# A change to a kernel

A Trainium2 kernel in raw Bass. Each change is traced through the code before it is run; then its result is given, and at the end why.

## The inputs

From the reference program:

~~~python
kernel_name = 'mk_gnn_resnorm_d4_gnn_r8_2a2450'
~~~

The reference program's inputs, by name, type and shape:

~~~text
x: float32 [3750, 128]
src: int32 [123750]
dst: int32 [123750]
edge_attr_10: float32 [123750, 10]
edge_attr_4: float32 [123750, 4]
edge_type_32: int32 [123750]
edge_weight: float32 [123750]
edge_weight1: float32 [123750, 1]
node_vec1: float32 [3750, 1]
L0_gnn_basis1: float32 [8, 128, 128]
L0_gnn_coeff1: float32 [32, 8]
L0_gnn_bias1: float32 [128]
L0_gnn_basis2: float32 [8, 128, 128]
L0_gnn_coeff2: float32 [32, 8]
L0_gnn_bias2: float32 [128]
L1_gnn_weight: float32 [128, 128]
L1_gnn_bias: float32 [128]
L2_gnn_W1: float32 [128, 128]
L2_gnn_as1: float32 [8, 16]
L2_gnn_ad1: float32 [8, 16]
L2_gnn_b1: float32 [128]
L2_gnn_W2: float32 [128, 128]
L2_gnn_as2: float32 [8, 16]
L2_gnn_ad2: float32 [8, 16]
L2_gnn_b2: float32 [128]
L3_gnn_W_sc0: float32 [32, 32]
L3_gnn_W_sc1: float32 [32, 32]
L3_gnn_W_l10: float32 [32, 32]
L3_gnn_W_l11: float32 [32, 32]
L3_gnn_W_l20: float32 [64, 32]
L3_gnn_W_l21: float32 [64, 32]
L3_gnn_W_fc1: float32 [10, 100]
L3_gnn_W_fc2: float32 [100, 128]
~~~

## The kernel

This version passes the check below. Parts that the changes do not touch are left out, as marked.

~~~python
from contextlib import ExitStack, contextmanager
import math
import concourse.bass as bass
from concourse import mybir
F32 = mybir.dt.float32
BF16 = mybir.dt.bfloat16
F16 = mybir.dt.float16
I32 = mybir.dt.int32
U8 = mybir.dt.uint8
ALU = mybir.AluOpType
ACT = mybir.ActivationFunctionType
AX_X = mybir.AxisListType.X
DVE_ENGINE = mybir.EngineType.DVE
ENGINES = {"SP": mybir.EngineType.SP, "ACT": mybir.EngineType.Activation}
P = 128
# ... lines 16 to 20 left out
NPAD = BLKS * P
LAST = N - (BLKS - 1) * P
ACC = NPAD + P
# ... lines 24 to 30 left out
EC = SB * SBATCHES
TAIL = E - (P - 1) * EC
CB = 44
# ... lines 34 to 53 left out
HOTS = 6
# ... lines 55 to 84 left out
    def ps(name, shape, dt):
        return ctx.enter_context(nc.psum_tensor(f"{tag}_{name}", shape, dt))
# ... lines 87 to 91 left out
def setup(env, inp, till_sorted):
    nc = env.nc
    env.ident = env.keep("ident", [P, P], F32)
    env.ident_bf = env.keep("ident_bf", [P, P], BF16)
    env.iota_bf = env.keep("iota_bf", [P, P], BF16)
    env.iota_row = env.keep("iota_row", [P, P], F32)
    env.above = env.keep("above", [P, P], F32)
    env.below = env.keep("below", [P, P], F32)
    env.ones = env.keep("ones", [P, P], F32)
    env.tile_mask = env.keep("tile_mask", [P, SLOT_BUFS], F32)
    env.head_mask = env.keep("head_mask", [P, HEADS], F32)
    env.head_sel = env.keep("head_sel", [P, HEADS], F32)
    env.head_sel_t = env.keep("head_sel_t", [HEADS, P], F32)
    env.head_rows = env.keep("head_rows", [P, P], F32)
    env.tile_sel = env.keep("tile_sel", [P, SLOT_BUFS], F32)
    env.other_tile = env.keep("other_tile", [P, SLOT_BUFS], F32)
    env.first_idx = env.keep("first_idx", [P, FIRSTS], I32)
    env.x = env.keep("x", [P, BLKS + 1, D], F32)
    env.stats = env.keep("stats", [P, BLKS, 6], F32)
    env.mean = env.keep("mean", [P, BLKS], F32)
    env.spread = env.keep("spread", [P, BLKS], F32)
    env.rstd = env.keep("rstd", [P, BLKS], F32)
    env.shift = env.keep("shift", [P, BLKS], F32)
    env.eps = env.keep("eps", [P, 1], F32)
# ... lines 116 to 118 left out
    with ExitStack() as ctx:
        sb, ps = stage_memory(nc, ctx, "setup")
# ... lines 121 to 123 left out
        def _(pool):
# ... lines 125 to 130 left out
            pool.iota(env.iota_row[:, :], pattern=[[1, P]], base=0, channel_multiplier=0,
# ... lines 132 to 149 left out
        def _(dve):
# ... lines 151 to 154 left out
            dve.tensor_copy(env.iota_bf[:, :], env.iota_row[:, :])
# ... lines 156 to 189 left out
        sb, ps = stage_memory(nc, ctx, "sort")
# ... lines 191 to 203 left out
def one_hots(dve, to, values, digits):
    wide = values.rearrange("p (q i) -> p q i", i=4).unsqueeze(2).to_broadcast(list(to.shape))
    return dve.tensor_tensor(to, wide, digits.unsqueeze(1).to_broadcast(list(to.shape)), ALU.is_equal)
def count_edges(env, inp, dst, records, layers, weights_dram, lo_rows, parts):
# ... lines 208 to 211 left out
    batches, quads = EC // CB, CB // 4
# ... lines 213 to 221 left out
    with ExitStack() as ctx:
        sb, ps = stage_memory(nc, ctx, "count")
# ... lines 224 to 231 left out
        hot_low = sb("hot_low", [P, bufs, quads, half_p, 4], F16)
        hot_top = sb("hot_top", [P, bufs, quads, tops, 4], F16)
# ... lines 234 to 248 left out
        turn_ps = ps("turn", [P, 1024], F16)
# ... lines 250 to 252 left out
        s = {n: env.sig(f"count_{n}").sem for n in (
            "tails", "loaded", "mix_loaded", "split", "prepared", "lo_turned", "lo_copied", "lo_stored",
            "above_made", "hot", "counted", "count1_ready", "summed", "attrs_loaded", "attrs_staged", "mixed",
# ... lines 256 to 315 left out
        def _(dve):
# ... lines 317 to 327 left out
            dve.tensor_copy(iota_wide[:, :, :], over_columns(env.iota_row[:, 0:half_p], 4))
# ... lines 329 to 333 left out
            for b in range(batches):
# ... lines 335 to 338 left out
                one_hots(dve, hot_low[:, b % bufs, :, :, :], low[:, now], iota_wide[:, :, :]).then_inc(s["hot"], 1)
# ... lines 340 to 359 left out
        def _(pe):
# ... lines 361 to 367 left out
            for b in range(batches):
                pe.wait_ge(s["hot"], b + 1)
# ... lines 370 to 376 left out
                if b == 1:
                    pe.wait_ge(s["prepared"], 1)
                    for j in range(SB):
                        mm = pe.transpose(turn_ps[0:SBATCHES, j * P:(j + 1) * P], lo[:, j * SBATCHES:(j + 1) * SBATCHES], ident[:, :])
# ... lines 381 to 390 left out
        def _(act):
# ... lines 392 to 398 left out
            act.copy(lo_t[:, :, :].rearrange("r j e -> r (j e)"), turn_ps[0:SBATCHES, :]).then_inc(s["lo_copied"], 1)
# ... lines 400 to 432 left out
def place_edges(env, records, lo_rows, table, parts):
# ... lines 434 to 441 left out
    with ExitStack() as ctx:
        sb, ps = stage_memory(nc, ctx, "place")
# ... lines 444 to 446 left out
        earlier = sb("earlier", [P, 2, SB, P], F16)
# ... lines 448 to 462 left out
        digits, above, lane = fixed[:, 0:P], fixed[:, P:2 * P], fixed[:, 2 * P:2 * P + 1]
        turn_ps = ps("turn", [P, 512], F32)
        s = {n: env.sig(f"place_{n}").sem for n in (
            "hot", "based", "added", "taken_copied", "owned", "rows_ready", "self_written", "x_turned", "x_ready",
# ... lines 467 to 475 left out
        def _(sp):
            def load_lo(b):
                if b >= lo_bufs:
                    sp.wait_ge(s["hot"], b - lo_bufs + 1)
# ... lines 480 to 496 left out
        def _(dve):
            def find_hots(b):
# ... lines 499 to 501 left out
                dve.tensor_tensor(hot_lo[:, j, :, :], over_rows(digits, SB), over_columns(lo[:, now], P), ALU.is_equal)
                dve.tensor_tensor(hot_hi[:, j, :, :], over_rows(digits[:, 0:BLKS], SB), over_columns(hi[:, now], BLKS), ALU.is_equal)
# ... lines 504 to 508 left out
                op.then_inc(s["hot"], 1)
# ... lines 510 to 532 left out
            dve.tensor_copy(digits, env.iota_row[:, :])
# ... lines 534 to 545 left out
        def _(pe):
            def turn_x(blk):
                if blk:
                    pe.wait_ge(s["x_ready"], blk)
                pe.transpose(turn_ps[:, 0:P], env.x[:, blk, :], env.ident[:, :]).then_inc(s["x_turned"], 1)
# ... lines 551 to 557 left out
                          stop=True).then_inc(s["table_made"], 1)
                if c == 0 and blk + 1 < BLKS:
                    turn_x(blk + 1)
            turn_x(0)
            for b in range(SBATCHES):
                j = b % 2
                left = list(table_chunks(b))
                pe.wait_ge(s["hot"], b + 1)
                for k in range(SB):
                    pe.matmul(own[j][:, k, 0:BLKS], earlier[:, j, k, :], hot_hi[:, j, k, :], start=k == 0, stop=True,
                              skip_group_check=True)
                    if k:
                        pe.wait_ge(s["taken_copied"], b * (SB - 1) + k)
                        pe.matmul(own[j][:, k, 0:BLKS], hot_lo_t[:, j, k, :], taken_in[:, k % 2, :], start=False, stop=True,
                                  skip_group_check=True)
                    pe.matmul(taken[j][:, 0:BLKS], hot_lo[:, j, k, :], hot_hi[:, j, k, :], start=k == 0, stop=True,
                              skip_group_check=True).then_inc(s["added"], 1)
                    if left and k in (2, 5):
                        make_table(left.pop(0))
                pe.wait_ge(s["based"], b + 1)
                for k in range(SB):
                    for digit in (high, low):
                        mm = pe.matmul(own[j][:, k, 0:BLKS], hot_lo_t[:, j, k, :], digit[:, j, :], start=False, stop=True,
                                       skip_group_check=True)
                mm.then_inc(s["owned"], 1)
        @block.scalar
        def _(act):
            def keep_x(blk):
                act.wait_ge(s["x_turned"], blk + 1)
                act.copy(x_t[:, blk % 2, :], turn_ps[:, 0:P]).then_inc(s["x_ready"], 1)
            def keep_table(n):
                half, at = n // 4, n % 4 * cols
                act.wait_ge(s["table_made"], n + 1)
                if half >= 3 and n % 4 == 0:
                    act.wait_ge(stored[half % 3], 16 * (half // 3))
                act.copy(made[half % 3][:, at:at + cols], out_ps[n % 2][:, :]).then_inc(s["table_out"], 1)
                if n % chunks == 0 and n // chunks + 1 < BLKS:
                    keep_x(n // chunks + 1)
            keep_x(0)
            for b in range(SBATCHES):
                left = list(table_chunks(b))
                for k in range(1, SB):
                    act.wait_ge(s["added"], b * SB + k)
                    act.copy(taken_in[:, k % 2, :], taken[b % 2][:, 0:BLKS]).then_inc(s["taken_copied"], 1)
                    if left and k in (3, 6):
                        keep_table(left.pop(0))
        @block.gpsimd
        def _(pool):
            for b in range(BLKS):
                m = P if b < BLKS - 1 else LAST
                pool.indirect_dma_start(records, bass.IndirectOffsetOnAxis(ap=node_row[0:m, b:b + 1], axis=0),
                                        node_rec[0:m, b, :], None).then_inc(s["self_written"], 16)
            for b in range(SBATCHES):
                pool.wait_ge(s["rows_ready"], b + 1)
                for k in range(SB):
                    pool.indirect_dma_start(records, bass.IndirectOffsetOnAxis(ap=rows[:, b % row_bufs, k:k + 1], axis=0),
                                            recs[:, b * SB + k, :], None).then_inc(scattered[b % row_bufs], 16)
            pool.wait_ge(s["self_written"], 16 * BLKS)
            for j in range(row_bufs):
                pool.wait_ge(scattered[j], 16 * SB * len(range(j, SBATCHES, row_bufs)))
# ... lines 618 to 623 stand in the diff
        pass
    def pool_at(self, pool, t):
        pass
    LISTS_AT = -1
    def pe_first(self, pe):
        pass
    def pe_at(self, pe, t):
        pass
    def clear(self, dve, acc):
        dve.memset(acc[:, :, :], 0.0)
    def dve_at(self, dve, t):
        pass
def small_tensors(env):
    def keep(name, shape):
        return env.keep(name, shape, F32)
    env.rel_bias = keep("rel_bias", [P, 1])
    env.gcn_w = keep("gcn_w", [P, D])
    env.gcn_bias = keep("gcn_bias", [P, D])
    env.gat_w = [keep(f"gat_w{k}", [P, TABLE_WIDTH]) for k in range(2)]
    env.gat_bias1 = keep("gat_bias1", [P, 1])
    env.gat_bias2 = keep("gat_bias2", [P, D])
    env.attr = keep("attr", [P, BLKS])
    env.wy = keep("wy", [P, D])
    env.w_out = keep("w_out", [P, 4, D])
    env.fc1 = keep("fc1", [8 * LEN, 8, HID])
    env.w2 = keep("w2", [HID, D + 2 * MUL])
class ReloadAndPrepare(Beside):
    WEIGHTS_AT, X_AT, X_STEP = 140, 90, 4
    LISTS_AT = 5 * PIECES
    def __init__(self, env, inp, records, weights_dram, weights, acc):
        self.env, self.inp, self.records, self.weights_dram, self.weights, self.acc = env, inp, records, weights_dram, weights, acc
    def memory(self, sb, ps):
        env = self.env
        self.rec = self.acc[:, 1, 0:3 * PIECE * REC].rearrange("p (j q k) -> p j q k", j=3, k=REC)
        self.dst = sb("dst", [P, FIRSTS * P], F32)
        self.att = sb("att", [P, 2, 2], F32)
        self.per_head = sb("per_head", [P, 2, 2 * HEADS], F32)
        self.w_t = sb("w_t", [P, 2, P], F32)
        self.wy_in = sb("wy_in", [P, D], F32)
        self.w_in = sb("w_in", [P, 4, 4, MUL], F32)
        self.fc2_in = sb("fc2_in", [HID, 4 * MUL], F32)
        self.base_ps = ps("base", [P, 2, 256], F32)
        self.turn_ps = ps("turn", [P, 512], F32)
        self.small_ps = ps("small", [P, 512], F32)
        self.s = {n: env.sig(f"prep_{n}").sem for n in (
# ... lines 669 to 674 stand in the diff
        for c in range(PIECES):
            if c >= 3:
                sp.wait_ge(s["placed"], c - 2)
                sp.wait_ge(s["weighed"], c - 2)
            sp.dma_start(self.rec[:, c % 3, :, :], rows[:, c * PIECE:(c + 1) * PIECE, :]).then_inc(self.got[c % 3], 16)
            if c == 2:
                sp.dma_start(env.rel_bias[:, :], inp["L0_gnn_bias2"].rearrange("(f o) -> f o", o=1)).then_inc(s["big_in"], 16)
        sp.dma_start(self.weights[:, :, :], self.weights_dram.rearrange("r (d f) -> d r f", d=D)).then_inc(s["big_in"], 16)
        def column(name):
            return inp[name].rearrange("h (c o) -> (h c) o", o=1)
        def vectors(m):
            return slice(MUL + m, D, 3)
        whole = (BLKS - 1) * P
        l20, l21 = inp["L3_gnn_W_l20"], inp["L3_gnn_W_l21"]
        wy_in, w_in = self.wy_in, self.w_in
        loads = [(env.gcn_w[:, :], inp["L1_gnn_weight"]), (env.gcn_bias[:, :], inp["L1_gnn_bias"].partition_broadcast(P)),
                 (env.gat_bias1[:, :], inp["L2_gnn_b1"].rearrange("(f o) -> f o", o=1)),
                 (env.gat_bias2[:, :], inp["L2_gnn_b2"].partition_broadcast(P)),
                 (env.attr[:, 0:BLKS - 1], inp["node_vec1"][0:whole, :].rearrange("(b p) o -> p (b o)", p=P)),
                 (env.attr[0:LAST, BLKS - 1:BLKS], inp["node_vec1"][whole:N, :]),
                 (wy_in[0:MUL, 0:MUL], inp["L3_gnn_W_l10"]), (w_in[0:MUL, 0, 0, :], inp["L3_gnn_W_sc0"]),
                 (w_in[0:MUL, 1, 0, :], l20[0:MUL, :]), (self.fc2_in[:, :], inp["L3_gnn_W_fc2"])]
        for k in range(2):
            loads += [(env.gat_w[k][:, 0:D], inp[f"L2_gnn_W{k + 1}"]), (self.att[:, k, 0:1], column(f"L2_gnn_as{k + 1}")),
                      (self.att[:, k, 1:2], column(f"L2_gnn_ad{k + 1}"))]
        for m in range(3):
            lo = MUL + MUL * m
            loads += [(wy_in[vectors(m), lo:lo + MUL], inp["L3_gnn_W_l11"]), (w_in[vectors(m), 0, 1 + m, :], inp["L3_gnn_W_sc1"]),
                      (w_in[lo:lo + MUL, 1, 1 + m, :], l21[MUL:2 * MUL, :]),
                      (w_in[MUL * m:MUL * (m + 1), 2, 1 + m, :], l21[0:MUL, :]),
                      (w_in[MUL * m:MUL * (m + 1), 3, 0, :], l20[MUL:2 * MUL, :])]
        for i in range(8):
            loads.append((env.fc1[LEN * i:LEN * (i + 1), i, :], inp["L3_gnn_W_fc1"]))
        self.small_loads = len(loads)
        sp.wait_ge(s["zeroed"], 1)
        for to, frm in loads:
            sp.dma_start(to, frm, allow_slow_non_contiguous=True).then_inc(s["small_in"], 16)
        sp.wait_ge(s["small_in"], 16 * len(loads))
        sp.wait_ge(s["big_in"], 32)
    def act(self, act):
        env, s = self.env, self.s
        def weigh(c):
            own = slice(c * PIECE, (c + 1) * PIECE)
            act.wait_ge(self.got[c % 3], 16 * (c // 3 + 1))
            act.copy(env.w1[:, own], self.rec[:, c % 3, :, R_W1])
            act.copy(env.w[:, own], self.rec[:, c % 3, :, R_W])
            act.copy(env.start[:, own], self.rec[:, c % 3, :, R_START]).then_inc(s["weighed"], 1)
        for c in range(PIECES):
            weigh(c)
        act.wait_ge(s["big_in"], 32)
        for q in range(-(-NPAD // 512)):
            cols = slice(q * 512, min(NPAD, q * 512 + 512))
            act.wait_ge(s["x_turned"], q + 1)
            act.activation(self.acc[:, 0, cols], self.turn_ps[:, 0:cols.stop - cols.start], ACT.Identity,
                           bias=env.rel_bias[:, 0:1]).then_inc(s["x_kept"], 1)
        act.wait_ge(s["w_turned"], 1)
        act.copy(self.w_t[:, :, :].rearrange("p k d -> p (k d)"), self.small_ps[:, 0:2 * P]).then_inc(s["w_kept"], 1)
        act.wait_ge(s["scored"], 1)
        for k in range(2):
            act.copy(env.gat_w[k][:, D:], self.small_ps[:, 256 + 32 * k:256 + 32 * k + 2 * HEADS])
    def pool_at(self, pool, t):
        if t % PIECE == 0:
            pool.wait_ge(self.s["indexed"], t // PIECE + 1)
    def base(self, pe, c):
        pe.wait_ge(self.s["dst_ready"], c + 1)
        if c >= 2:
            pe.wait_ge(self.s["placed"], c - 1)
        pe.matmul(self.base_ps[:, c % 2, 0:PIECE], self.env.ones[0:1, :], self.dst[0:1, c * PIECE:(c + 1) * PIECE], start=True,
                  stop=True).then_inc(self.s["based"], 1)
    def pe_first(self, pe):
        for c in range(2):
            self.base(pe, c)
    def pe_at(self, pe, t):
        env, s = self.env, self.s
        if t % 5 == 2 and 2 <= t // 5 < PIECES:
            self.base(pe, t // 5)
        q = (t - self.X_AT) // self.X_STEP
        if (t - self.X_AT) % self.X_STEP == 0 and 0 <= q * 4 < BLKS:
            if q:
                pe.wait_ge(s["x_kept"], q)
            for k, b in enumerate(range(4 * q, min(BLKS, 4 * q + 4))):
                mm = pe.transpose(self.turn_ps[:, k * P:(k + 1) * P], env.x[:, b, :], env.ident[:, :])
            mm.then_inc(s["x_turned"], 1)
        if t == self.WEIGHTS_AT:
            pe.wait_ge(s["small_in"], 16 * self.small_loads)
            for k in range(2):
                mm = pe.transpose(self.small_ps[:, k * P:(k + 1) * P], env.gat_w[k][:, 0:D], env.ident[:, :])
            mm.then_inc(s["w_turned"], 1)
        if t == self.WEIGHTS_AT + 10:
            pe.wait_ge(s["w_kept"], 1)
            pe.wait_ge(s["att_ready"], 1)
            for k in range(2):
                mm = pe.matmul(self.small_ps[:, 256 + 32 * k:256 + 32 * k + 2 * HEADS], self.w_t[:, k, :],
                               self.per_head[:, k, :], start=True, stop=True)
            mm.then_inc(s["scored"], 1)
        if t == self.WEIGHTS_AT + 20:
            for j in range(FIRSTS):
                mm = pe.matmul(self.base_ps[:, 0, j:j + 1], self.dst[0:1, j * P:(j + 1) * P], env.ones[0:1, 0:1], start=True,
                               stop=True)
            mm.then_inc(s["firsts"], 1)
    def take(self, dve, c):
        env, s, rec = self.env, self.s, self.rec[:, c % 3, :, :]
        own = slice(c * PIECE, (c + 1) * PIECE)
        dve.wait_ge(self.got[c % 3], 16 * (c // 3 + 1))
        dve.tensor_copy(env.tab_idx[:, own], rec[:, :, R_TAB]).then_inc(s["indexed"], 1)
        dve.tensor_copy(self.dst[:, own], rec[:, :, R_DST]).then_inc(s["dst_ready"], 1)
        dve.tensor_copy(env.win[:, 2 + own.start:2 + own.stop], rec[0:1, :, R_DST])
        dve.tensor_copy(env.src_idx[:, own], rec[:, :, R_SRC])
        dve.wait_ge(s["based"], c + 1)
        dve.tensor_tensor(env.dst_rel[:, own], self.dst[:, own], self.base_ps[:, c % 2, 0:PIECE],
                          ALU.subtract).then_inc(s["placed"], 1)
    def clear(self, dve, acc):
        env, s = self.env, self.s
        for c in range(2):
            self.take(dve, c)
        for t in (self.wy_in[:, :], self.w_in[:, :, :, :], env.fc1[:, :, :]):
            dve.memset(t, 0.0)
        dve.memset(env.attr[:, :], 0.0).then_inc(s["zeroed"], 1)
        dve.memset(acc[:, :, :], 0.0)
        dve.memset(self.acc[:, 0, NPAD:], 0.0)
        dve.memset(self.dst[:, TILES:], 0.0)
        dve.memset(env.win[:, 0:2], N)
        for t, fill in ((env.src_idx, 0), (env.tab_idx, 0), (env.dst_rel, 200.0), (env.w, 0.0), (env.w1, 0.0), (env.start, 0.0)):
            dve.memset(t[:, TILES:], fill)
        dve.wait_ge(s["weighed"], 2)
    def dve_at(self, dve, t):
        env, s = self.env, self.s
        if t % 5 == 0 and 2 <= t // 5 < PIECES:
            self.take(dve, t // 5)
            dve.wait_ge(s["weighed"], t // 5 + 1)
        if t == self.WEIGHTS_AT:
            dve.wait_ge(s["small_in"], 16 * self.small_loads)
            for k in range(2):
                for i in range(2):
                    last = dve.tensor_scalar(self.per_head[:, k, i * HEADS:(i + 1) * HEADS], env.head_mask[:, :],
                                             self.att[:, k, i:i + 1], None, ALU.mult)
            last.then_inc(s["att_ready"], 1)
            mix, keep = math.cos(math.pi / 8.0), math.sin(math.pi / 8.0)
            fan, fan_two, neighbors = math.sqrt(MUL), math.sqrt(2 * MUL), math.sqrt(16.0)
            edge_part = mix / (fan_two * neighbors)
            dve.tensor_scalar(env.wy[:, :], self.wy_in[:, :], 1.0 / fan, None, ALU.mult)
            for i, scale in enumerate((keep / fan, edge_part, edge_part, edge_part / math.sqrt(3.0))):
                dve.tensor_scalar(env.w_out[:, i, 0:MUL], self.w_in[:, i, 0, :], scale, None, ALU.mult)
                dve.tensor_scalar(env.w_out[:, i, MUL:D].rearrange("p (w m) -> p m w", m=3), self.w_in[:, i, 1:4, :], scale, None,
                                  ALU.mult)
            norm = 1.0 / math.sqrt(HID)
            for to, frm in ((0, 0), (1, 2), (2, 2), (3, 2), (4, 1), (5, 3)):
                dve.tensor_scalar(env.w2[:, to * MUL:(to + 1) * MUL], self.fc2_in[:, frm * MUL:(frm + 1) * MUL], norm, None, ALU.mult)
        if t == self.WEIGHTS_AT + 30:
            dve.wait_ge(s["firsts"], 1)
            dve.tensor_copy(env.first_idx[:, :], self.base_ps[:, 0, 0:FIRSTS])
# ... lines 826 to 830 left out
        sb, ps = stage_memory(nc, ctx, "table2")
# ... lines 832 to 890 left out
def gather_rows(pool, env, table, idx, bufs, landed, free, free_at, count=TILES):
# ... lines 892 to 898 left out
def window_starts(env, g, late=0):
# ... lines 900 to 902 left out
def one_hots_on_act(act, env, tile, count, dist, hot, made, made_at, ready, ready_at):
    if ready_at is not None:
        act.wait_ge(ready, ready_at)
    for k in range(count):
        last = act.activation(dist[:, k, :], env.iota_row[:, :], ACT.Abs, scale=-1.0, bias=env.dst_rel[:, bass.ds(tile + k, 1)])
    last.then_inc(made, 1)
    act.wait_ge(made, made_at)
    act.activation(hot, dist[:, 0:count, :], ACT.Relu, scale=-1.0, bias=1.0).then_inc(ready, count)
# ... lines 911 to 913 left out
    AT_ONCE = 32
    def __init__(self, env, tag, kind, first, count, idx, table, sb, numbers):
        self.env, self.kind, self.first, self.count, self.idx, self.table = env, kind, first, count, idx, table
        self.tiles = range(first, first + count * self.STEP, self.STEP)
        assert count % 2 == 0 and count >= 2 and self.tiles[-1] < USED
        self.rows = sb(f"rows_{kind}", [P, 2, D], F32)
        self.bytes_at = sb(f"bytes_at_{kind}", [P, count], I32)
        lane = 32 * list(ENGINES).index(kind)
        self.numbers = numbers[lane:lane + 1, 0:count * P]
        self.listed = env.nc.dram_tensor(f"{tag}_listed_{kind}", (count, P), I32, kind="Internal").ap()
        self.list_made, self.list_out, self.list_in = (
            env.sig(f"{tag}_{n}_{kind}").sem for n in ("list_made", "list_out", "list_in"))
        self.landed = [env.sig(f"{tag}_side_landed_{kind}{j}").sem for j in range(2)]
    def landed_at(self, t):
        n = self.tiles.index(t)
        return self.landed[n % 2], 16 * P * (n // 2 + 1)
    def buffer(self, t):
        return self.rows[:, self.tiles.index(t) % 2, :]
    def make_list(self, dve):
        dve.tensor_scalar(self.bytes_at[:, :], self.idx[:, self.first:self.tiles[-1] + 1:self.STEP], self.ROW, None,
                          ALU.mult).then_inc(self.list_made, 1)
    def program(self, eng, multiplied, multiplied_at):
        eng.wait_ge(self.list_made, 1)
        eng.dma_start(self.listed.rearrange("n p -> p n"), self.bytes_at[:, :],
                      allow_slow_non_contiguous=True).then_inc(self.list_out, 16)
        eng.wait_ge(self.list_out, 16)
        eng.dma_start(self.numbers, self.listed.rearrange("(o n) p -> o (n p)", o=1)).then_inc(self.list_in, 16)
        eng.wait_ge(self.list_in, 16)
        table_bytes = self.table.bitcast(U8).rearrange("n f -> (n f)").rearrange("(o k) -> o k", o=1)
        def fetch(n, j):
            for c in range(0, P, self.AT_ONCE):
                numbers = self.env.nc.values_load_multi_w_load_instructions(
                    self.numbers[:, bass.ds(n * P + c, self.AT_ONCE)], engines=[ENGINES[self.kind]], min_val=0,
                    max_val=(self.table.shape[0] - 1) * self.ROW,
                    skip_runtime_bounds_check_because="the records hold row numbers of the table")[1]
                for e in range(self.AT_ONCE):
                    eng.dma_start(self.rows[c + e:c + e + 1, j, :].bitcast(U8),
                                  table_bytes[:, bass.ds(numbers[e], self.ROW)]).then_inc(self.landed[j], 16)
        for j in range(2):
            fetch(j, j)
        with eng.Fori(1, self.count // 2) as i:
            for j in range(2):
                eng.wait_ge(multiplied, i * (2 * self.STEP) + multiplied_at(self.first + (j - 2) * self.STEP + 1))
                fetch(i * 2 + j, j)
def sum_over_slots(env, tag, idx, table, weight, acc, aside, degree=False, beside=None, banks=BANKS, stream=0):
    nc = env.nc
    parts = 2 if degree else 1
    depth = 24
    beside = beside or Beside()
    with ExitStack() as ctx:
        sb, ps = stage_memory(nc, ctx, tag)
        rows = sb("rows", [P, depth, D], F32)
        hot = sb("hot", [P, HOTS, P], F32)
        sums = [ps(f"sums{j}", [P, 512], F32) for j in range(banks)]
        if stream:
            streamed = ps("streamed", [P, 512], F32)
            wide = sb("wide", [P, stream], BF16)
        landed = [env.sig(f"landed{k}") for k in range(depth)]
        names = ("hot_ready", "multiplied", "added")
        sig = {n: env.sig(f"sum_{n}") for n in names}
# ... lines 974 to 979 stand in the diff
        groups = range(-(-USED // SLOT_BUFS))
        def gathered(t):
            return len([u for u in range(t % depth, t + 1, depth) if u not in side_of])
        block = ctx.enter_context(nc.Block(no_gpsimd_drain=True))
        def tiles(g):
            return range(g * SLOT_BUFS, min(USED, (g + 1) * SLOT_BUFS))
        @block.sync
        def _(sp):
            beside.sync(sp)
            if "SP" in by_row:
                by_row["SP"].program(sp, s["multiplied"], v["multiplied"])
        @block.gpsimd
        def _(pool):
            for t in range(USED):
                beside.pool_at(pool, t)
                if t in side_of:
                    continue
                if t >= depth:
                    pool.wait_ge(s["multiplied"], v["multiplied"](t - depth + 1))
                pool.indirect_dma_start(rows[:, t % depth, :], None, table, bass.IndirectOffsetOnAxis(ap=idx[:, t:t + 1], axis=0)
                                        ).then_inc(landed[t % depth].sem, 16)
        @block.scalar
        def _(act):
            beside.act(act)
            if "ACT" in by_row:
                by_row["ACT"].program(act, s["multiplied"], v["multiplied"])
# ... lines 1006 to 1013 stand in the diff
                    side.make_list(dve)
            if degree:
                for bank in sums:
                    dve.memset(bank[:, P:2 * P], 0.0)
            if stream:
                dve.memset(wide[:, :], 0.0)
            dve.drain().then_inc(s["added"], banks)
            for t in range(HOTS - 1):
                build(t)
            for g in groups:
                starts = window_starts(env, g)
                for t in tiles(g):
                    if t + HOTS - 1 < USED:
                        build(t + HOTS - 1)
                    dve.wait_ge(s["multiplied"], v["multiplied"](t + 1))
                    dve.wait_ge(s["added"], v["added"](t + banks))
                    window = acc[:, :, bass.ds(starts[t % SLOT_BUFS], P)]
                    dve.tensor_tensor(window, window, sums[t % banks][:, 0:parts * P].rearrange("p (a n) -> p a n", a=parts),
                                      ALU.add).then_inc(s["added"], 1)
                    beside.dve_at(dve, t)
                    if t == beside.LISTS_AT:
                        for side in by_row.values():
                            side.make_list(dve)
        @block.tensor
        def _(pe):
            beside.pe_first(pe)
            for t in range(USED):
                beside.pe_at(pe, t)
                bank = sums[t % banks]
                if t in side_of:
                    pe.wait_ge(*side_of[t].landed_at(t))
                    tile_rows = side_of[t].buffer(t)
                else:
                    pe.wait_ge(landed[t % depth].sem, landed[t % depth].at(16 * gathered(t)))
                    tile_rows = rows[:, t % depth, :]
                pe.wait_ge(s["hot_ready"], v["hot_ready"](t + 1))
                pe.wait_ge(s["added"], v["added"](t + 1))
                if degree:
                    pe.matmul(bank[0:1, P:2 * P], env.ones[:, 0:1], hot[:, t % HOTS, :], start=True, stop=True)
                pe.matmul(bank[:, 0:P], tile_rows, hot[:, t % HOTS, :], start=True,
                          stop=True).then_inc(s["multiplied"], 1)
                if stream:
                    pe.matmul(streamed[:, 0:stream], wide[:, 0:P], wide[:, :], start=True, stop=True)
        for n, count in (("hot_ready", USED), ("multiplied", USED), ("added", USED + banks)):
            sig[n].passed(count)
        for k in range(depth):
            landed[k].passed(16 * len([t for t in range(k, USED, depth) if t not in side_of]))
def unit_blocks(u):
    return range(u * UNIT, (u + 1) * UNIT)
def find_spread(dve, env, own):
    (even_mean, even_m2), (odd_mean, odd_m2) = ((env.stats[:, own, k + 1], env.stats[:, own, k + 2]) for k in (0, 3))
    dve.tensor_tensor(env.spread[:, own], even_mean, odd_mean, ALU.subtract)
    dve.tensor_tensor(env.mean[:, own], even_mean, odd_mean, ALU.add)
    dve.tensor_tensor(env.rstd[:, own], even_m2, odd_m2, ALU.add)
    dve.drain()
    dve.scalar_tensor_tensor(env.spread[:, own], env.spread[:, own], 0.25, env.spread[:, own], ALU.mult, ALU.mult)
    dve.drain()
    return dve.scalar_tensor_tensor(env.rstd[:, own], env.rstd[:, own], 1.0 / D, env.spread[:, own], ALU.mult, ALU.add)
def find_shift(dve, env, own):
# ... lines 1073 to 1089 left out
def finish_layer(env, tag, how, table, weights=None, width=None, scale=None):
    nc = env.nc
    with ExitStack() as ctx:
        sb, ps = stage_memory(nc, ctx, tag)
# ... lines 1094 to 1222 left out
                for k, b in enumerate(unit_blocks(u)):
                    last = act.activation(to[:, k, :], frm[:, k, :], ACT.Identity, scale=scale[:, b:b + 1])
                last.then_inc(s["taken"], 1)
            how.act_first(act)
            root(0)
            for u in range(UNITS + 1):
                if u % 2 and u // 2 + 1 < PAIRS:
                    root(u // 2 + 1)
                if u < UNITS - 1:
                    norm(u)
                if weights is not None:
                    if u:
                        keep(u - 1)
                    if u >= 2 and u - 2 not in taken_by_dve:
                        take(u - 2)
        @block.sync
        def _(sp):
            count = 0
            for g in range(PAIRS):
                last = g == PAIRS - 1
                for part in ((2 * g,), (2 * g + 1,)) if last else ((2 * g, 2 * g + 1),):
                    own, u = slice(part[0] * UNIT, (part[-1] + 1) * UNIT), part[-1]
                    if weights is None:
                        if u == UNITS - 1:
                            sp.wait_ge(s["normed_last"], 1)
                        else:
                            sp.wait_ge(s["normed"], u + 1)
                        frm = env.x
                    else:
                        for v in part:
                            wait_taken(sp, v)
                        frm = rows
                    sp.dma_start(table.rearrange("(b p) f -> p b f", p=P)[:, own, :], frm[:, own, :]).then_inc(s["stored"], 16)
                    count += 1
            sp.wait_ge(s["stored"], 16 * count)
class RelationalEnd(Finish):
    updates = False
    def __init__(self, env, acc):
        self.env, self.acc = env, acc
    def produce(self, pe, to, blk):
        return pe.transpose(to, self.acc[:, 0, blk * P:(blk + 1) * P], self.env.ident[:, :])
def relational_layer(env, inp, records, weights_dram, table, x_table, acc):
    with ExitStack() as ctx:
        weights = ctx.enter_context(env.nc.sbuf_tensor("rel_weights", [P, REL, D], F32))
        acc1 = ctx.enter_context(env.nc.sbuf_tensor("rel_acc", [P, 1, ACC], F32))
        prepare = ReloadAndPrepare(env, inp, records, weights_dram[REL:2 * REL, :], weights, acc)
        sum_over_slots(env, "relsum1", env.tab_idx, table, env.w1, acc1, beside=prepare, banks=4, stream=512,
                       aside=(("SP", 222, 10), ("ACT", 262, 10)))
        second_table(env, weights, table, acc1[:, 0, :], inp["L0_gnn_bias1"])
    class FromX(Beside):
        def clear(self, dve, acc):
            pass
    sum_over_slots(env, "relsum2", env.tab_idx, table, env.w1, acc[:, 0:1, :], beside=FromX(), stream=512,
                   aside=(("SP", 63, 12), ("ACT", 103, 12)))
    finish_layer(env, "relout", RelationalEnd(env, acc), x_table)
class GraphSum(Beside):
    CROSSING_AT = 560
    def __init__(self, env, flags, acc):
        self.env, self.flags, self.acc = env, flags, acc
    def memory(self, sb, ps):
        self.wide = sb("flags_wide", [P, SLOT_BUFS, HEADS], F32)
        self.row_crossed = sb("row_crossed", [P, GRPS], F32)
        self.by_tile = sb("by_tile", [P, 1024], F32)
# ... lines 1286 to 1291 stand in the diff
        for q in self.quads():
            if q:
                pe.wait_ge(self.s["x_kept"], q)
            for k, b in enumerate(range(4 * q, min(BLKS, 4 * q + 4))):
                mm = pe.transpose(self.turn_ps[:, k * P:(k + 1) * P], self.env.x[:, b, :], self.env.ident[:, :])
            mm.then_inc(self.s["x_turned"], 1)
    def act(self, act):
        for q in self.quads():
            cols = slice(q * 512, min(NPAD, q * 512 + 512))
            act.wait_ge(self.s["x_turned"], q + 1)
            act.copy(self.acc[:, 0, cols], self.turn_ps[:, 0:cols.stop - cols.start]).then_inc(self.s["x_kept"], 1)
        for g in range(GRPS):
            act.wait_ge(self.s["kept"], g + 1)
            act.copy(self.wide[:, :, :], over_columns(self.env.start[:, g * SLOT_BUFS:(g + 1) * SLOT_BUFS], HEADS)).then_inc(self.s["wide"], 1)
    def clear(self, dve, acc):
        flags, s = self.flags, self.s
        dve.memset(acc[:, 1, :], 0.0)
        dve.memset(acc[:, 0, NPAD:], 0.0)
        last = slice(GRPS * P, None)
        for name, fill in (("goes_on", 0.0), ("reset", -BIG), ("lead", 0.0)):
            dve.memset(flags[name][:, last], fill)
            firsts = flags[name][:, 0:GRPS * P].rearrange("p (g e) -> p g e", e=P)[:, :, 0:1]
            dve.memset(firsts, fill)
        dve.memset(flags["entered"][:, GRPS:], -BIG)
        dve.memset(flags["crossed"][:, :], -BIG)
        dve.memset(self.by_tile[:, TILES:], 0.0)
        dve.drain().then_inc(s["kept"], 1)
        dve.wait_ge(s["x_turned"], len(self.quads()))
        x = self.env.x[:, 0:BLKS, :]
        dve.tensor_tensor(x, x, over_rows(self.env.gcn_bias[:, :], BLKS), ALU.add)
        dve.wait_ge(s["x_kept"], len(self.quads()))
    def pe_at(self, pe, t):
        s = self.s
        g = t // 8
        if t % 8 == 4 and g < GRPS:
            pe.wait_ge(s["wide"], g + 1)
            pe.transpose(self.flag_ps[:, 0:P], self.wide[:, :, :].rearrange("p c h -> p (c h)"), self.env.ident[:, :]).then_inc(s["turned"], 1)
        if t in (self.CROSSING_AT, self.CROSSING_AT + 8):
            half = (t - self.CROSSING_AT) // 8
            pe.wait_ge(s["by_tile"], 1)
            if half:
                pe.wait_ge(s["crossed"], 1)
            pe.matmul(self.turn_ps[0:HEADS, :], self.env.head_sel[:, :], self.by_tile[:, half * 512:half * 512 + 512],
                      start=True, stop=True).then_inc(s["folded"], 1)
    def dve_at(self, dve, t):
        flags, s = self.flags, self.s
        g = t // 8
        if t % 8 == 5 and g < GRPS:
            cols = slice(g * P + 1, (g + 1) * P)
            dve.wait_ge(s["turned"], g + 1)
            starts = self.flag_ps[:, 1:P]
            dve.tensor_scalar(flags["goes_on"][:, cols], starts, -1.0, 1.0, ALU.mult, ALU.add)
            dve.tensor_scalar(flags["reset"][:, cols], starts, -BIG, None, ALU.mult)
            dve.tensor_scalar(flags["entered"][:, g:g + 1], self.flag_ps[:, 0:1], -BIG, None, ALU.mult).then_inc(s["kept"], 1)
            dve.drain()
            dve.tensor_tensor_scan(flags["lead"][:, cols], flags["reset"][:, cols], flags["reset"][:, cols], 0.0, ALU.min, ALU.min)
        if t == self.CROSSING_AT - 8:
            ends = flags["lead"][:, 0:GRPS * P].rearrange("p (g e) -> p g e", e=P)[:, :, P - 1:P]
            dve.drain()
            dve.tensor_tensor(self.row_crossed[:, :].unsqueeze(2), ends, flags["entered"][:, 0:GRPS].unsqueeze(2), ALU.min)
            dve.drain()
            dve.tensor_tensor(self.by_tile[:, 0:TILES].rearrange("p (g k) -> p g k", k=SLOT_BUFS),
                              over_columns(self.row_crossed[:, :], SLOT_BUFS), over_rows(self.env.tile_mask[:, :], GRPS),
                              ALU.mult).then_inc(s["by_tile"], 1)
        if t in (self.CROSSING_AT + 4, self.CROSSING_AT + 12):
            half = (t - self.CROSSING_AT) // 8
            cols = slice(half * 512, min(TILES, half * 512 + 512))
            dve.wait_ge(s["folded"], half + 1)
            dve.tensor_copy(flags["crossed"][:, cols], self.turn_ps[0:HEADS, 0:cols.stop - cols.start]).then_inc(s["crossed"], 1)
class GraphEnd(Finish):
    def __init__(self, env, acc):
        self.env, self.acc = env, acc
    def memory(self, sb, ps, spare):
        self.deg_ps = spare
        self.dinv = sb("dinv", [P, BLKS], F32)
        self.turned, self.floored, self.rooted = (self.env.sig(f"gcn_{n}").sem for n in ("deg_turned", "deg_floored", "deg_rooted"))
    def pe_first(self, pe):
        for b in range(BLKS):
            mm = pe.transpose(self.deg_ps[:, b:b + 1], self.acc[0:1, 1, b * P:(b + 1) * P], self.env.ident[0:1, 0:1])
        mm.then_inc(self.turned, 1)
    def dve_first(self, dve):
        dve.wait_ge(self.turned, 1)
        dve.tensor_scalar(self.dinv[:, :], self.deg_ps[:, 0:BLKS], 1.0, None, ALU.max).then_inc(self.floored, 1)
        dve.wait_ge(self.rooted, 1)
        dve.reciprocal(self.dinv[:, :], self.dinv[:, :])
        dve.drain()
    def act_first(self, act):
        act.wait_ge(self.floored, 1)
        act.activation(self.dinv[:, :], self.dinv[:, :], ACT.Sqrt).then_inc(self.rooted, 1)
    def produce(self, pe, to, blk):
        return pe.matmul(to, self.acc[:, 0, blk * P:(blk + 1) * P], self.env.gcn_w[:, :], start=True, stop=True)
    def update(self, dve, u, made):
        for k, b in enumerate(unit_blocks(u)):
            x_blk = self.env.x[:, b, :]
            last = dve.scalar_tensor_tensor(x_blk, made[:, k * P:(k + 1) * P], self.dinv[:, b:b + 1], x_blk, ALU.mult, ALU.add)
        return last
def gcn_layer(env, x_in, flags, acc, table):
    sum_over_slots(env, "gcnsum", env.src_idx, x_in, env.w, acc, degree=True, beside=GraphSum(env, flags, acc),
                   banks=5, stream=256, aside=(("SP", 79, 12),))
    finish_layer(env, "gcnout", GraphEnd(env, acc), table, env.gat_w[0], TABLE_WIDTH)
def attend(env, tag, table, flags, first_dst, acc, added_to_x=None):
    nc = env.nc
    width = D + 2 * HEADS
    with ExitStack() as ctx:
        sb, ps = stage_memory(nc, ctx, tag)
# ... lines 1397 to 1416 left out
        hot = sb("hot", [P, SLOT_BUFS, P], F32)
        dist = sb("dist", [P, 4, P], F32)
        turn_ps = ps("turn", [P, 2, 256], F32)
        p_ps = [ps(f"p{f}", [P, 512], F32) for f in range(PHASES)]
        small_ps = ps("small", [P, 512], F32)
        fold_ps, spread_ps, factor_ps = (small_ps[:, k * SLOT_BUFS:(k + 1) * SLOT_BUFS] for k in range(3))
# ... lines 1423 to 1432 left out
        firsts_ps = small_ps[:, 256:256 + HEADS * FIRSTS]
# ... lines 1434 to 1457 left out
        def _(act):
# ... lines 1459 to 1482 left out
            def build(g, turn):
                act.wait_ge(s["multiplied"], g * SLOT_BUFS + v["multiplied"](held - SLOT_BUFS + 4 * turn + 4))
                to = slice(turn % 4 * 4, turn % 4 * 4 + 4)
                one_hots_on_act(act, env, g * SLOT_BUFS + 4 * turn, 4, dist, hot[:, to, :], s["dist_ready"],
# ... lines 1487 to 1522 left out
        def _(dve):
            def softmax_step(g, step):
                cols = bass.ds(g * P, P)
                source, dest = turn_ps[:, 0, 0:P], turn_ps[:, 1, 0:P]
# ... lines 1527 to 1616 left out
        def _(pe):
            def turn_scores(g, f):
                pe.wait_ge(s["scores_staged"], g * 4 + v["scores_staged"](len(turns_of(g))))
                pe.wait_ge(s["kept"], g + v["kept"](1))
                for k in range(2):
                    mm = pe.transpose(turn_ps[:, k, 0:P], scores[:, f, k, :, :].rearrange("p k h -> p (k h)"), env.ident[:, :])
# ... lines 1623 to 1646 left out
            def group(g, f, last=False):
                next_f = (f + 1) % PHASES
                pe.wait_ge(s["p_ready"], g + v["p_ready"](1))
                for k in range(tiles_of(g)):
# ... lines 1651 to 1666 left out
                    pe.matmul(bank[:, 0, 0:P], scaled[:, j, :, :].rearrange("p h c -> p (h c)"), hot[:, k, :], start=True,
                              stop=True)
                    pe.matmul(bank[:, 1, 0:P], p_wide[:, f, k, :], hot[:, k, :], start=True,
# ... lines 1670 to 1699 left out
        sb, ps = stage_memory(nc, ctx, "between")
# ... lines 1701 to 1780 left out
        self.env, self.acc = env, acc
# ... lines 1782 to 1814 left out
def convolve(env, tag, table, records, fc1, w2, acc):
# ... lines 1816 to 1819 left out
    with ExitStack() as ctx:
        sb, ps = stage_memory(nc, ctx, tag)
        rec = sb("rec", [P, TILES + SLOT_BUFS, REC], F32)
        rows = sb("rows", [P, SLOT_BUFS, D], F32)
        hot = sb("hot", [P, 8, P], F32)
# ... lines 1825 to 1863 left out
        def _(act):
# ... lines 1865 to 1873 left out
            def build(g, turn, count=4):
                act.wait_ge(s["multiplied"], g * SLOT_BUFS + (SLOT_BUFS - 8 + 4 * turn + 4))
                to = slice(turn % 2 * 4, turn % 2 * 4 + 2)
                one_hots_on_act(act, env, g * SLOT_BUFS + 4 * turn, 2, dist, hot[:, to, :], s["dist_ready"], g * 4 + (turn + 1),
# ... lines 1878 to 1906 left out
        def _(dve):
            def build(tile, j):
                dve.tensor_scalar(hot[:, j, :], env.iota_row[:, :], env.dst_rel[:, bass.ds(tile, 1)], None,
# ... lines 1910 to 1946 left out
        def _(pe):
# ... lines 1948 to 1968 left out
            def group(g, count):
                for k in range(count):
# ... lines 1971 to 1989 left out
                    pe.matmul(sums[j][:, 0:P], message[:, j, 0:D], hot[:, k % 8, :], start=True, stop=True)
                    for i in range(2):
                        mm = pe.matmul(sums[j][0:vec, (i + 1) * P:(i + 2) * P], message[:, j, D + i * vec:D + (i + 1) * vec],
                                       hot[:, k % 8, :], start=True, stop=True)
# ... lines 1994 to 2002 left out
        sb, ps = stage_memory(nc, ctx, "tpout")
# ... lines 2004 to 2097 left out
def build(nc, inp, out):
    with ExitStack() as ctx:
# ... lines 2100 to 2102 left out
        env = Env(nc, ctx)
# ... lines 2104 to 2106 left out
        x_table = dram("x_table", (NPAD, D))
        relation_rows = dram("relation_table", (NPAD * REL, D))
        weights_dram = dram("relation_weights", (2 * REL, D * D))
        gat_table = dram("gat_table", (NPAD, TABLE_WIDTH))
        tensor_table = dram("tensor_table", (NPAD, D))
# ... lines 2112 to 2117 left out
        env.src_idx = env.keep("src_idx", [P, TILES + PHASES * SLOT_BUFS], I32)
        env.dst_rel = env.keep("dst_rel", [P, TILES + SLOT_BUFS], F32)
        env.win = env.keep("win", [1, 2 + TILES], I32)
# ... lines 2121 to 2123 left out
        env.tab_idx = env.keep("tab_idx", [P, TILES + SLOT_BUFS], I32, till_summed)
        env.w = env.keep("w", [P, TILES + SLOT_BUFS], F32, till_summed)
        env.w1 = env.keep("w1", [P, TILES + SLOT_BUFS], F32, till_summed)
        env.start = env.keep("start", [P, TILES + SLOT_BUFS], F32, till_summed)
# ... lines 2128 to 2155 left out
~~~

## The check

Each version is built for the chip and then run in the instruction-level simulator with its race detector on. The run must end, and the outputs must be finite and agree with the reference within bounds. A version can fail by a data race, a semaphore race, a deadlock, NaN or inf, wrong values, a read of memory that it has not written, or a refusal by the build. The simulator fills memory that was never written with NaN and refuses most reads of bytes that still belong to an earlier tile. The race detector takes semaphore waits and drains, with what follows from them, as order. Queue order serves between TensorE's matmuls and transposes, except in the row-tile case below; on another engine it does not order a compute instruction's write after an earlier compute instruction's read, whatever the distance. It also counts as data races, when nothing orders them, two engines on one PSUM bank and 32-partition quadrant, reads included; two matmuls from different row tiles of one tiling mode into one bank and quadrant; and two Pool instructions in which different Q7 cores both read or both write the same 16 partitions, the cores being counted from each operand's start partition. A wait on an engine's compute instruction covers its earlier compute instructions. Most reads of SBUF or PSUM bytes last written under another tensor's name are refused, padding included.

## Change 1, to the kernel above

~~~diff
--- before.py
+++ after.py
@@ -618,6 +618,8 @@
 class Beside:
     def memory(self, sb, ps):
         pass
+    def digits(self, ps):
+        return ps("digits", [P, 512], F32)[:, 0:P]
     def sync(self, sp):
         pass
     def act(self, act):
@@ -669,6 +671,8 @@
             "dst_ready", "based", "placed", "indexed", "weighed", "x_turned", "x_kept", "zeroed", "small_in", "big_in",
             "att_ready", "w_turned", "w_kept", "scored", "firsts")}
         self.got = [env.sig(f"prep_got{j}").sem for j in range(3)]
+    def digits(self, ps):
+        return self.base_ps[:, 0, P:2 * P]
     def sync(self, sp):
         env, inp, s = self.env, self.inp, self.s
         rows = self.records.rearrange("(p q) k -> p q k", p=P)
@@ -974,6 +978,7 @@
         s = {n: v.sem for n, v in sig.items()}
         v = {n: v.at for n, v in sig.items()}
         beside.memory(sb, ps)
+        digits = beside.digits(ps)
         numbers = sb("numbers", [64, max(count for _, _, count in aside) * P], I32)
         by_row = {kind: RowByRow(env, tag, kind, first, count, idx, table, sb, numbers) for kind, first, count in aside}
         side_of = {t: r for r in by_row.values() for t in r.tiles}
@@ -1006,8 +1011,9 @@
         @block.vector
         def _(dve):
             def build(t):
-                dve.tensor_scalar(hot[:, t % HOTS, :], env.iota_row[:, :], env.dst_rel[:, t:t + 1], weight[:, t:t + 1],
+                dve.tensor_scalar(hot[:, t % HOTS, :], digits, env.dst_rel[:, t:t + 1], weight[:, t:t + 1],
                                   ALU.is_equal, ALU.mult).then_inc(s["hot_ready"], 1)
+            dve.tensor_copy(digits, env.iota_row[:, :])
             beside.clear(dve, acc)
             if beside.LISTS_AT < 0:
                 for side in by_row.values():
@@ -1286,6 +1292,8 @@
         self.flag_ps = ps("flags_turn", [P, 512], F32)
         self.turn_ps = ps("x_turn", [P, 512], F32)
         self.s = {n: self.env.sig(f"graph_{n}").sem for n in ("x_turned", "x_kept", "wide", "turned", "kept", "by_tile", "folded", "crossed")}
+    def digits(self, ps):
+        return self.flag_ps[:, 2 * P:3 * P]
     def quads(self):
         return range(-(-NPAD // 512))
     def pe_first(self, pe):
~~~

### Trace

1. The hunks, in order.
- `Beside.digits`: a new PSUM tensor `[P, 512]` F32, one bank, view `[:, 0:P]`. Used by `FromX` (relsum2).
- `ReloadAndPrepare.digits`: `base_ps[:, 0, P:2 * P]`, columns 128:256 of the `[P, 2, 256]` F32 bank.
- `digits = beside.digits(ps)` follows `beside.memory`.
- `build` reads `digits` (PSUM) in place of `env.iota_row` (SBUF). A new first DVE instruction, `dve.tensor_copy(digits, env.iota_row[:, :])`, carries no wait and no increment.
- `GraphSum.digits`: `flag_ps[:, 2 * P:3 * P]`, columns 256:384 of the `flags_turn` bank.

2. Space. relsum1: 4 `sums`, `streamed`, `base`, `turn`, `small` = 8 banks, none added. relsum2: `BANKS` + `streamed` + `digits`; the value of `BANKS` is left out. gcnsum: 5 + 1 + `flags_turn` + `x_turn` = 8, none added.

3. Legality. The copy writes F32 into PSUM from VectorE. `build` has one PSUM tensor input and two F32 SBUF pointer scalars. The Trainium skill, PSUM — Partial Sum Buffer, allows VectorE 4-byte writes and one PSUM tensor input. The copy writes all 128 columns before any `build`, and `dve.drain().then_inc(s["added"], banks)` stands between them, so the read follows the write.

4. Are the digit bytes overwritten? `base` writes `base_ps[:, c % 2, 0:PIECE]`; for even `c` this stays below column 128 if `PIECE` is at most 128, and `PIECE` is left out. The `firsts` matmuls write columns `0:FIRSTS`. The `flag_ps` transpose writes `0:P`, clear of 256:384. `start=True` clears written-bits, not data, so unwritten columns keep the digits.

5. The new copy in relsum1 against `pe_first`. `base(pe, 0)` waits `dst_ready >= 1`, incremented in `take(dve, 0)` inside `clear`, after the copy. A wait on an engine's compute instruction covers its earlier compute instructions, so the copy precedes both opening matmuls. These are covered back by `dve.wait_ge(s["based"], c + 1)` before the first `build`. This pair closes.

6. Builds in relsum1 against later `base` matmuls. `base_ps` is 2 × 256 × 4 = 2048 bytes per partition, one bank. The matmul output spans 128 partitions, as does `digits`. The same skill page warns that a different address in one bank and quadrant still collides. `pe_at` issues `base(pe, 2)` at t = 12, provided `PIECES > 2`; the sync loop's `c >= 3` branch and three buffers point to more than two pieces.
- DVE order: builds 0 to 4; then trip t runs `build(t + 5)`, the waits, the add, `dve_at(t)`.
- Trip 10: `build(15)`, add 10, `take(dve, 2)`. Its `dst_ready` increment reaches 3, then `dve.wait_ge(s["based"], 3)` holds DVE.
- PE at t = 12: `base(2)` waits `dst_ready >= 3`, which covers builds up to 15. `build(16)` lies in trip 11, behind the `based >= 3` wait.
- PE reaches t = 12 after tile 11, which needs `added` relative 12, that is 4 + 8 adds, met by add 7. No cycle.
- In general `base(c)` sits at t = 5c + 2, between `dst_ready >= c + 1` and `based >= c + 1`, up to c = `PIECES - 1`. These matmuls are fenced on both sides.

7. The `firsts` matmuls at t = 160 (`WEIGHTS_AT + 20`) write `base_ps[:, 0, j:j + 1]` with no wait of their own.
- What PE has seen: tile 159 waited `hot_ready` for 160 builds, so builds up to 159, and `added` relative 160 = 4 + 156 adds, so add 155. Add 155 follows `build(160)` in the DVE queue. Builds up to 160 are covered.
- What DVE does next: `build(161)` opens trip 156, after the wait for `multiplied` of tile 155 only. Builds 162 to 164 follow waits on tiles 156 to 158. `build(165)` follows the wait on tile 159, issued before the `firsts` matmuls.
- The first DVE wait that covers them is `multiplied` of tile 160 in trip 160, ahead of `build(166)`; `dve.wait_ge(s["firsts"], 1)` comes at t = 170.
- Builds 161 to 165 therefore read the `base` bank unordered against TensorE writes to it. relsum1 reaches t = 160, since its side tiles start at 222 and 262. A `based` wait inside this window would cover only an earlier `base` matmul.

8. gcnsum. At t = 4 PE waits `s["wide"] >= 1` and transposes into `flag_ps[:, 0:P]`. With `banks=5`, tile 3 waited `hot_ready` for 4 builds and `added` relative 4, met by the drain alone. Builds 4 to 9 read `flag_ps`; `build(9)` follows only the wait on tile 3. `turned` is waited at trip 5. The same conflict recurs at t = 12, 20 and every group below `GRPS`.

9. relsum2. The `digits` bank is touched by DVE only. The one open item is the bank count of step 2.

10. Weighing. Step 7 shows two engines on one bank and quadrant with no semaphore between them on any schedule, and it comes first in run order. Step 8 repeats the fault in a later stage. A refusal for space would come earlier, but it rests on the unseen `BANKS`. The forecast is a data race, as a PSUM bank conflict between the `firsts` matmuls and `build`'s reads of `base_ps`.

Verdict before the run: it fails with a data race (chance of passing: 3 in 100).

### Result

The version failed with a data race.

~~~text
PsumBankConflict: PSUM bank conflict (core 0): PE WRITE(relsum1_base) and the earlier DVE READ(relsum1_base) both use PSUM bank 5, partitions 0-31, and nothing orders them: the earlier instruction is DVE instruction #2941 and engine PE is only synchronized with DVE instructions through #2934.
Prior Instruction I-26255 : DVE TensorScalarPtr out=[dt.float32@relsum1_hot_set+256:[[768, 128], [1, 128]]] in=[dt.float32@relsum1_base_set+128:[[512, 128], [1, 128]], dt.float32@dst_rel_set+164:[[1024, 128], [1, 1]], dt.float32@w1_set+164:[[1024, 128], [1, 1]]] op0=AluOpType.is_equal reverse0=False op1=AluOpType.mult reverse1=False apply_transpose=False is_tensor_scalar_addr=False is_scalar_tensor_tensor=False is_tensor_tensor_scan=False negate_second_output=False  update:S[sum_hot_ready_2]++1
Current Instruction I-35597 :  PE Matmult out=[dt.float32@relsum1_base_set:[[512, 128], [1, 1]]] in=[dt.float32@ones_set:[[128, 1], [1, 1]], dt.float32@relsum1_dst_set:[[1024, 1], [1, 128]]] start_tensor_calc=True stop_tensor_calc=True tile_size=(32, 128) tile_position=(0, 0) 
~~~

## Trying a fix

Step 7 found it: the PE write is the first `firsts` matmul, the DVE read is `build(164)` (`dst_rel` +164, `hot` slot 2), #2941 against coverage through #2934. Step 8 holds too. Each stage needs a digit bank that TensorE never writes; one fewer `sums` bank supplies it.

~~~diff
--- before.py
+++ after.py
@@ -672,6 +672,4 @@
             "att_ready", "w_turned", "w_kept", "scored", "firsts")}
         self.got = [env.sig(f"prep_got{j}").sem for j in range(3)]
-    def digits(self, ps):
-        return self.base_ps[:, 0, P:2 * P]
     def sync(self, sp):
         env, inp, s = self.env, self.inp, self.s
@@ -1273,5 +1271,5 @@
         acc1 = ctx.enter_context(env.nc.sbuf_tensor("rel_acc", [P, 1, ACC], F32))
         prepare = ReloadAndPrepare(env, inp, records, weights_dram[REL:2 * REL, :], weights, acc)
-        sum_over_slots(env, "relsum1", env.tab_idx, table, env.w1, acc1, beside=prepare, banks=4, stream=512,
+        sum_over_slots(env, "relsum1", env.tab_idx, table, env.w1, acc1, beside=prepare, banks=3, stream=512,
                        aside=(("SP", 222, 10), ("ACT", 262, 10)))
         second_table(env, weights, table, acc1[:, 0, :], inp["L0_gnn_bias1"])
@@ -1293,6 +1291,4 @@
         self.turn_ps = ps("x_turn", [P, 512], F32)
         self.s = {n: self.env.sig(f"graph_{n}").sem for n in ("x_turned", "x_kept", "wide", "turned", "kept", "by_tile", "folded", "crossed")}
-    def digits(self, ps):
-        return self.flag_ps[:, 2 * P:3 * P]
     def quads(self):
         return range(-(-NPAD // 512))
@@ -1396,5 +1392,5 @@
 def gcn_layer(env, x_in, flags, acc, table):
     sum_over_slots(env, "gcnsum", env.src_idx, x_in, env.w, acc, degree=True, beside=GraphSum(env, flags, acc),
-                   banks=5, stream=256, aside=(("SP", 79, 12),))
+                   banks=4, stream=256, aside=(("SP", 79, 12),))
     finish_layer(env, "gcnout", GraphEnd(env, acc), table, env.gat_w[0], TABLE_WIDTH)
 def attend(env, tag, table, flags, first_dst, acc, added_to_x=None):
~~~

Both stages inherit `Beside.digits`, a bank only VectorE touches. Space stays at eight: relsum1 has 3 + 1 + 3 + 1, gcnsum 4 + 1 + 2 + 1. The `added` counts all follow `banks`, and fewer banks make TensorE wait for later adds. At t = 12 tile 11 needs add 8, already done when `take` blocks after add 10, so no cycle appears. relsum2 was built with its extra bank. A left-out dependence is the remaining risk. Chance of passing: 93 in 100.

The patched version passed the check.

The run confirms that both stages fit with a digit bank of their own, and that three and four `sums` banks bring no deadlock or race; it was not run on a chip. "Each stage needs" is too wide: relsum2 already had such a bank, and fences would serve too, in relsum1 as a `firsts` wait after add 155. The patch cures the fault and gives up one tile of overlap. The gcnsum hunks were not tested alone.

## Why change 1 failed

The rule comes from the Trainium skill, PSUM — Partial Sum Buffer: two engines on one bank and quadrant collide even at different columns, unless a semaphore orders them. In the kernel before the change, `build` read SBUF; the `base` bank's other VectorE reads were fenced by `dst_ready`, `based`, `placed`, `added` and `firsts`. On a chip, overlap in time raises `PSUM_COLLISION` and the reader can get wrong data.

The trace in hindsight. Step 7 decided it, and it holds. Steps 2, 4, 6 and 9 rested on the unprinted `BANKS`, `PIECE` and `PIECES`. The failing run got past the build, which settles the space doubt over relsum2's extra bank. The matmuls of step 6 drew no report before this one. Step 8's conflict in gcnsum was never reached in a run; the patched version does not have it, since it drops `GraphSum.digits` and gives the digits a bank that only VectorE touches.

To carry over. When a constant that one engine reads on every trip moves into spare columns of a PSUM bank, list every other engine's access to that bank, one-off ones included. Check that each one in a quadrant that the constant occupies is ordered against the reads before it and after it, because disjoint columns do not separate them.
